# A change to a kernel

A Trainium2 kernel in Tile. Each change is traced through the code before it is run; then its result is given, and at the end why.

## The inputs

From the reference program:

~~~python
kernel_name = 'mk_xattn_ffn_d4_seqx_r8_94c0ba'
~~~

The reference program's inputs, by name, type and shape:

~~~text
x: float32 [32, 64, 128]
ctx_1024: float32 [32, 64, 128]
L0_xattn_ln1_g: float32 [128]
L0_xattn_ln1_b: float32 [128]
L0_xattn_ln2_g: float32 [128]
L0_xattn_ln2_b: float32 [128]
L0_xattn_Wq: float32 [128, 1024]
L0_xattn_Wkv: float32 [128, 2048]
L0_xattn_Wo: float32 [1024, 128]
L0_ffn_ln_gamma: float32 [128]
L0_ffn_ln_beta: float32 [128]
L0_ffn_fc1_q: int32 [128, 512]
L0_ffn_fc1_scales: float32 [1, 512]
L0_ffn_fc1_bias: float32 [512]
L0_ffn_fc2_q: int32 [512, 128]
L0_ffn_fc2_scales: float32 [4, 128]
L0_ffn_fc2_bias: float32 [128]
L1_xattn_Wq: float32 [128, 128]
L1_xattn_bq: float32 [128]
L1_xattn_Wk: float32 [128, 128]
L1_xattn_bk: float32 [128]
L1_xattn_Wv: float32 [128, 128]
L1_xattn_bv: float32 [128]
L1_xattn_Wo: float32 [128, 128]
L1_xattn_bo: float32 [128]
L1_ffn_w_r1: float32 [128, 32]
L1_ffn_b_r1: float32 [32]
L1_ffn_w_r2: float32 [32, 8]
L1_ffn_b_r2: float32 [8]
L1_ffn_w_h1: float32 [128, 32]
L1_ffn_b_h1: float32 [32]
L1_ffn_w_h2: float32 [32, 1]
L1_ffn_b_h2: float32 [1]
L1_ffn_expert_w1: float32 [8, 256, 64]
L1_ffn_expert_b1: float32 [8, 64]
L1_ffn_expert_w2: float32 [8, 64, 384]
L1_ffn_expert_b2: float32 [8, 384]
L1_ffn_w_s1: float32 [256, 64]
L1_ffn_b_s1: float32 [64]
L1_ffn_w_s2: float32 [64, 384]
L1_ffn_b_s2: float32 [384]
L1_ffn_shared_weight: float32 []
L1_ffn_w_f1: float32 [128, 256]
L1_ffn_b_f1: float32 [256]
L1_ffn_w_f2: float32 [256, 128]
L1_ffn_b_f2: float32 [128]
L1_ffn_integration_weight: float32 [128]
L1_ffn_mu: float32 [128]
L2_xattn_Wq: float32 [128, 128]
L2_xattn_bq: float32 [128]
L2_xattn_Wk: float32 [128, 128]
L2_xattn_bk: float32 [128]
L2_xattn_Wv: float32 [128, 128]
L2_xattn_bv: float32 [128]
L2_xattn_Wo: float32 [128, 128]
L2_xattn_bo: float32 [128]
L2_ffn_W_in: float32 [128, 512]
L2_ffn_b_in: float32 [512]
L2_ffn_W_out: float32 [512, 128]
L2_ffn_b_out: float32 [128]
L3_xattn_Wq: float32 [128, 128]
L3_xattn_bq: float32 [128]
L3_xattn_Wk: float32 [128, 128]
L3_xattn_bk: float32 [128]
L3_xattn_Wv: float32 [128, 128]
L3_xattn_bv: float32 [128]
L3_xattn_Wo: float32 [128, 128]
L3_xattn_bo: float32 [128]
L3_ffn_gate_w: float32 [8, 128]
L3_ffn_weight: float32 [8, 128, 128]
~~~

## The kernel

This version passes the check below.

~~~python
import math
from contextlib import ExitStack
from types import SimpleNamespace
import numpy as np
import concourse.bass as bass
import concourse.tile as tile
from concourse import bass_isa, mybir
from concourse._compat import with_exitstack
from concourse.masks import make_identity
F32 = mybir.dt.float32
I32 = mybir.dt.int32
AF = mybir.ActivationFunctionType
ALU = mybir.AluOpType
AX = mybir.AxisListType
P = 128
NT = 16
NG = 4
GT = 4
GN = GT * P
UT = 2
UN = UT * P
S = 64
EPS = 1e-5
NEG = -1.0e30
ROUND = 12582912.0
DT = 0.1
NE = 9
COLS = [
    ("L0_xattn_ln1_g", 1), ("L0_xattn_ln1_b", 1), ("L0_xattn_ln2_g", 1), ("L0_xattn_ln2_b", 1),
    ("L0_ffn_ln_gamma", 1), ("L0_ffn_ln_beta", 1), ("L0_ffn_fc1_bias", 4), ("L0_ffn_fc2_bias", 1),
    ("L1_xattn_bq", 1), ("L1_xattn_bk", 1), ("L1_xattn_bv", 1), ("L1_xattn_bo", 1),
    ("L1_ffn_b_r1", 1), ("L1_ffn_b_r2", 1), ("L1_ffn_b_h1", 1), ("L1_ffn_w_h2", 1), ("L1_ffn_b_h2", 1),
    ("L1_ffn_expert_b1", 4), ("L1_ffn_b_s1", 1), ("L1_ffn_expert_b2", 24), ("L1_ffn_b_s2", 3),
    ("L1_ffn_shared_weight", 1), ("L1_ffn_b_f1", 2), ("L1_ffn_b_f2", 1),
    ("L1_ffn_integration_weight", 1), ("L1_ffn_mu", 1),
    ("L2_xattn_bq", 1), ("L2_xattn_bk", 1), ("L2_xattn_bv", 1), ("L2_xattn_bo", 1),
    ("L2_ffn_b_in", 4), ("L2_ffn_b_out", 1),
    ("L3_xattn_bq", 1), ("L3_xattn_bk", 1), ("L3_xattn_bv", 1), ("L3_xattn_bo", 1),
]
COL_AT = {}
for _name, _n in COLS:
    COL_AT[_name] = sum(n for _, n in COLS[: len(COL_AT)])
NCOL = sum(n for _, n in COLS)
SINGLE = ("L1_ffn_b_h2", "L1_ffn_shared_weight")
def col(K, name, i=0):
    at = COL_AT[name] + i
    return K.cols[:, at : at + 1]
def wide(K, shape, name):
    return K.ps.tile(shape, F32, tag="wide", name=name, bufs=3)
def narrow(K, shape, name):
    return K.ps.tile(shape, F32, tag="narrow", name=name, bufs=2)
def ln_stats(K, pool, xg):
    nc = K.nc
    n = xg.shape[1]
    st = pool.tile([P, n, 6], F32, name="ln_st")
    mv = pool.tile([P, n, 2], F32, name="ln_mv")
    for t in range(n):
        nc.vector.bn_stats(st[:, t, :], xg[:, t, :])
        nc.vector.bn_aggr(mv[:, t, :], st[:, t, :])
    rs = pool.tile([P, n], F32, name="ln_rs")
    nc.vector.tensor_scalar(rs, mv[:, :, 1], EPS, None, ALU.add)
    rstd = pool.tile([P, n], F32, name="ln_rstd")
    nc.gpsimd.tensor_tensor(rstd, rs, K.neghalf.to_broadcast([P, n]), ALU.pow)
    return mv, rstd
def ln_twice(K, pool, mv, rstd):
    nc = K.nc
    v2 = pool.tile([P, GT], F32, name="ln_v2")
    nc.vector.tensor_tensor(v2, mv[:, :, 1], rstd, ALU.mult)
    nc.vector.tensor_tensor(v2, v2, rstd, ALU.mult)
    nc.vector.tensor_scalar(v2, v2, EPS, None, ALU.add)
    r2 = pool.tile([P, GT], F32, name="ln_r2")
    nc.gpsimd.tensor_tensor(r2, v2, K.neghalf.to_broadcast([P, GT]), ALU.pow)
    nc.vector.tensor_tensor(r2, r2, rstd, ALU.mult)
    return r2
def ln_apply(K, out, xg, mv, rstd):
    for t in range(xg.shape[1]):
        K.nc.vector.tensor_scalar(
            out[:, t, :], xg[:, t, :], mv[:, t, 0:1], rstd[:, t : t + 1], ALU.subtract, ALU.mult
        )
def normed(K, pool, xg, name):
    mv, rstd = ln_stats(K, pool, xg)
    xn = pool.tile(list(xg.shape), F32, name=name)
    ln_apply(K, xn, xg, mv, rstd)
    return xn
def turned(K, src, name):
    ps = narrow(K, [P, src.shape[1] * P], name)
    for t in range(src.shape[1]):
        K.nc.tensor.transpose(ps[:, t * P : (t + 1) * P], src[:, t, :], K.ident)
    return ps
def softmax(K, pool, src, mask, n, k, sub_engine, name):
    nc = K.nc
    e = pool.tile([P, n, k], F32, name=f"{name}_e")
    if mask is not None:
        nc.vector.tensor_tensor(e, src, mask.unsqueeze(1).to_broadcast([P, n, k]), ALU.add)
        src = e
    nm = pool.tile([P, n], F32, name=f"{name}_nm")
    nc.vector.tensor_reduce(nm, src, AX.X, ALU.max, negate=True)
    sub_engine.tensor_tensor(e, src, nm.unsqueeze(2).to_broadcast([P, n, k]), ALU.add)
    nc.scalar.activation(e, e, AF.Exp)
    rs = pool.tile([P, n], F32, name=f"{name}_rs")
    nc.vector.tensor_reduce(rs, e, AX.X, ALU.add)
    nc.vector.reciprocal(rs, rs)
    return e, rs
def bias_row(K, pool, terms, name):
    nc = K.nc
    ps = narrow(K, [P, P], f"{name}_ps")
    for i, (vec, mat) in enumerate(terms):
        nc.tensor.matmul(
            ps, vec.to_broadcast([P, P]), mat, start=(i == 0), stop=(i == len(terms) - 1)
        )
    row = pool.tile([P, P], F32, name=name)
    nc.vector.tensor_copy(row, ps)
    return row
def top2(K, pool, lg, below, name):
    nc = K.nc
    n = lg.shape[1]
    full = [P, n, 8]
    hots, tops = [], []
    for i in range(2):
        m = pool.tile([P, n], F32, name=f"{name}_m{i}")
        nc.vector.tensor_reduce(m, lg, AX.X, ALU.max)
        s = pool.tile(full, F32, name=f"{name}_s{i}")
        nc.vector.tensor_tensor(s, lg, m.unsqueeze(2).to_broadcast(full), ALU.is_equal)
        nc.vector.tensor_tensor(s, s, K.rank.unsqueeze(1).to_broadcast(full), ALU.mult)
        ms = pool.tile([P, n], F32, name=f"{name}_ms{i}")
        nc.vector.tensor_reduce(ms, s, AX.X, ALU.max)
        hot = pool.tile(full, F32, name=f"{name}_hot{i}")
        nc.vector.tensor_tensor(hot, s, ms.unsqueeze(2).to_broadcast(full), ALU.is_equal)
        if i == 0:
            rest = pool.tile(full, F32, name=f"{name}_rest")
            nc.vector.scalar_tensor_tensor(rest, hot, below, lg, ALU.mult, ALU.add)
            lg = rest
        hots.append(hot)
        tops.append(m)
    return hots, tops
def constants(K, pool):
    nc = K.nc
    K.ident = pool.tile([P, P], F32, name="ident")
    make_identity(nc, K.ident)
    K.neghalf = pool.tile([P, 1], F32, name="neghalf")
    nc.vector.memset(K.neghalf, -0.5)
    K.pair_mask = pool.tile([P, P], F32, name="pair_mask")
    nc.vector.memset(K.pair_mask, NEG)
    for b in range(2):
        nc.vector.memset(K.pair_mask[b * S : (b + 1) * S, b * S : (b + 1) * S], 0.0)
    K.causal = pool.tile([P, S], F32, name="causal")
    K.outside = pool.tile([P, S], F32, name="outside")
    nc.gpsimd.memset(K.causal, 0.0)
    nc.gpsimd.memset(K.outside, 0.0)
    for b in range(2):
        half = slice(b * S, (b + 1) * S)
        nc.gpsimd.affine_select(
            out=K.causal[half, :], in_=K.causal[half, :], compare_op=ALU.is_ge, fill=NEG,
            base=0, pattern=[[-1, S]], channel_multiplier=1,
        )
        for sign in (1, -1):
            nc.gpsimd.affine_select(
                out=K.outside[half, :], in_=K.outside[half, :], compare_op=ALU.is_ge, fill=1.0,
                base=16, pattern=[[-sign, S]], channel_multiplier=sign,
            )
    K.head = pool.tile([P, 16], F32, name="head")
    nc.gpsimd.memset(K.head, 1.0)
    nc.gpsimd.affine_select(
        out=K.head, in_=K.head, compare_op=ALU.is_ge, fill=0.0,
        base=0, pattern=[[-8, 16]], channel_multiplier=1,
    )
    nc.gpsimd.affine_select(
        out=K.head, in_=K.head, compare_op=ALU.is_ge, fill=0.0,
        base=7, pattern=[[8, 16]], channel_multiplier=-1,
    )
    K.parity = pool.tile([P, P], F32, name="parity")
    nc.vector.memset(K.parity, 0.0)
    by_head = K.parity.rearrange("p (j r d) -> p j r d", r=2, d=8)
    for r in range(2):
        nc.vector.memset(by_head[r * S : (r + 1) * S, :, r, :], 1.0)
    K.rank = pool.tile([P, 8], F32, name="rank")
    for e in range(8):
        nc.vector.memset(K.rank[:, e : e + 1], float(8 - e))
def context(K):
    K.ctxT = []
    for g in range(NG):
        ps = turned(K, K.ctx[g], "ctx_ps")
        ct = K.const.tile([P, GN], F32, name=f"ctxT{g}")
        K.nc.scalar.copy(ct, ps)
        K.ctxT.append(ct)
def l0_xattn(K):
    with (
        K.tc.tile_pool(name="l0x_g", bufs=2, reuse_waits="tile") as gp,
        K.tc.tile_pool(name="l0x_t", bufs=2, reuse_waits="tile") as tp,
    ):
        for g in range(NG):
            nc = K.nc
            xg = K.x[g]
            kv = gp.tile([P, 2 * GT, 2 * S], F32, name="kv")
            cn = normed(K, gp, K.ctx[g], "cn")
            ps = turned(K, cn, "cn_ps")
            nc.vector.tensor_scalar(
                kv[:, :, 0:S], ps.rearrange("p (b s) -> p b s", s=S),
                col(K, "L0_xattn_ln1_g"), col(K, "L0_xattn_ln1_b"), ALU.mult, ALU.add,
            )
            mv, rstd = ln_stats(K, gp, xg)
            r12 = ln_twice(K, gp, mv, rstd)
            lat = gp.tile([P, GT, P], F32, name="lat")
            ln_apply(K, lat, xg, mv, r12)
            ps = turned(K, lat, "lat_ps")
            nc.vector.tensor_scalar(
                kv[:, :, S : 2 * S], ps.rearrange("p (b s) -> p b s", s=S),
                col(K, "L0_xattn_ln2_g"), col(K, "L0_xattn_ln2_b"), ALU.mult, ALU.add,
            )
            for t in range(GT):
                l0_xattn_tile(K, tp, kv[:, 2 * t : 2 * t + 2, :], xg[:, t, :])
def l0_xattn_tile(K, tp, kv, x):
    nc = K.nc
    qT = tp.tile([P, 8, P], F32, name="qT")
    ps = wide(K, [P, 8, P], "q_ps")
    for c in range(8):
        nc.tensor.matmul(
            ps[:, c, :].rearrange("p (b s) -> p b s", s=S),
            K.Wq[:, c * P : (c + 1) * P], kv[:, :, S : 2 * S], start=True, stop=True,
        )
    nc.scalar.activation(qT, ps, AF.Copy, scale=1.0 / math.sqrt(64.0))
    kT = tp.tile([P, 8, 2 * P], F32, name="kT")
    kvf = kv.rearrange("p b s -> p (b s)")
    for hf in range(2):
        ps = wide(K, [P, 4, 2 * P], "k_ps")
        for j in range(4):
            c = hf * 4 + j
            nc.tensor.matmul(
                ps[:, j, :], K.Wkv[:, c * P : (c + 1) * P], kvf, start=True, stop=True
            )
        nc.scalar.copy(kT[:, hf * 4 : hf * 4 + 4, :], ps)
    vs = []
    for b in range(2):
        ps = wide(K, [P, 1024], "v_ps")
        for n in range(2):
            nc.tensor.matmul(
                ps[:, n * 512 : (n + 1) * 512], kv[:, b, :],
                K.Wkv[:, 1024 + n * 512 : 1024 + (n + 1) * 512], start=True, stop=True,
            )
        v = tp.tile([P, 1024], F32, name=f"v{b}")
        nc.vector.tensor_copy(v, ps)
        vs.append(v)
    o = tp.tile([P, 16, S], F32, name="o")
    for hf in range(2):
        ps = wide(K, [P, 2, 4, P], "s_ps")
        for j in range(4):
            for r in range(2):
                rows = slice(r * S, (r + 1) * S)
                for b in range(2):
                    nc.tensor.matmul(
                        ps[b * S : (b + 1) * S, r, j, :],
                        qT[rows, hf * 4 + j, b * S : (b + 1) * S],
                        kT[rows, hf * 4 + j, b * P : (b + 1) * P],
                        start=True, stop=True,
                    )
        e, rs = softmax(K, tp, ps.rearrange("p r j k -> p (r j) k"), None, 8, P, nc.vector, "s0")
        ps = wide(K, [P, 8, P], "p_ps")
        for i in range(8):
            nc.tensor.transpose(ps[:, i, :], e[:, i, :], K.ident)
        pT = tp.tile([P, 8, P], F32, name="pT")
        nc.scalar.copy(pT, ps)
        po = narrow(K, [P, 4, 2, S], "o_ps")
        for j in range(4):
            for r in range(2):
                h = (hf * 4 + j) * 2 + r
                for b in range(2):
                    nc.tensor.matmul(
                        po[b * S : (b + 1) * S, j, r, :],
                        pT[:, r * 4 + j, b * S : (b + 1) * S],
                        vs[b][:, h * S : (h + 1) * S],
                        start=True, stop=True,
                    )
        nc.vector.tensor_tensor(
            o[:, hf * 8 : hf * 8 + 8, :].rearrange("p (j r) d -> p j r d", r=2), po,
            rs.rearrange("p (r j) -> p j r", r=2).unsqueeze(3).to_broadcast([P, 4, 2, S]), ALU.mult,
        )
    ps = wide(K, [P, 8, P], "oT_ps")
    for c in range(8):
        nc.tensor.transpose(ps[:, c, :], o[:, 2 * c : 2 * c + 2, :].rearrange("p h d -> p (h d)"), K.ident)
    oT = tp.tile([P, 8, P], F32, name="oT")
    nc.scalar.copy(oT, ps)
    ps = narrow(K, [P, P], "wo_ps")
    for c in range(8):
        nc.tensor.matmul(ps, oT[:, c, :], K.Wo[:, c, :], start=(c == 0), stop=(c == 7))
    nc.vector.tensor_tensor(x, ps, x, ALU.add)
def l0_ffn(K):
    nc = K.nc
    with (
        K.tc.tile_pool(name="l0f_w", bufs=1, reuse_waits="tile") as wp,
        K.tc.tile_pool(name="l0f", bufs=2, reuse_waits="tile") as gp,
    ):
        w1 = wp.tile([P, 512], F32, name="w1")
        nc.vector.tensor_scalar(w1, K.fc1_q, -128.0, None, ALU.add)
        nc.vector.tensor_tensor(w1, w1, K.fc1_s, ALU.mult)
        w2 = wp.tile([P, 4, P], F32, name="w2")
        nc.vector.tensor_scalar(w2, K.fc2_q, -128.0, 0.5, ALU.add, ALU.mult)
        nc.vector.tensor_tensor(w2, w2, K.fc2_s, ALU.mult)
        b2 = bias_row(K, wp, [(col(K, "L0_ffn_fc2_bias"), K.ident)], "b2")
        nc.vector.tensor_scalar(b2, b2, 0.5, None, ALU.mult)
        for g in range(NG):
            xg = K.x[g]
            mv, rstd = ln_stats(K, gp, xg)
            r12 = ln_twice(K, gp, mv, rstd)
            xn = gp.tile([P, GT, P], F32, name="xn")
            ln_apply(K, xn, xg, mv, rstd)
            h = gp.tile([P, GT, P], F32, name="h")
            ln_apply(K, h, xg, mv, r12)
            ps = turned(K, h, "h_ps")
            hT = gp.tile([P, GN], F32, name="hT")
            nc.vector.tensor_scalar(
                hT, ps, col(K, "L0_ffn_ln_gamma"), col(K, "L0_ffn_ln_beta"), ALU.mult, ALU.add
            )
            yT = gp.tile([P, 4, GN], F32, name="yT")
            for c in range(4):
                ps = wide(K, [P, GN], "y_ps")
                nc.tensor.matmul(ps, w1[:, c * P : (c + 1) * P], hT, start=True, stop=True)
                nc.scalar.activation(yT[:, c, :], ps, AF.Silu, bias=col(K, "L0_ffn_fc1_bias", c))
            nc.gpsimd.tensor_tensor(xn, xn, b2.unsqueeze(1).to_broadcast([P, GT, P]), ALU.add)
            nc.gpsimd.tensor_tensor(xg, xg, xn, ALU.add)
            ps = narrow(K, [P, GT, P], "z_ps")
            for t in range(GT):
                for c in range(4):
                    nc.tensor.matmul(
                        ps[:, t, :], yT[:, c, t * P : (t + 1) * P], w2[:, c, :],
                        start=(c == 0), stop=(c == 3),
                    )
            nc.vector.tensor_tensor(xg, ps, xg, ALU.add)
def l1_xattn(K):
    nc = K.nc
    w = K.w["L1_xattn"]
    with (
        K.tc.tile_pool(name="l1x_w", bufs=1, reuse_waits="tile") as wp,
        K.tc.tile_pool(name="l1x", bufs=2, reuse_waits="tile") as gp,
    ):
        bo = bias_row(K, wp, [(col(K, "L1_xattn_bv"), w["Wo"]), (col(K, "L1_xattn_bo"), K.ident)], "l1_bo")
        for g in range(NG):
            xg = K.x[g]
            qn = normed(K, gp, xg, "qn")
            ps = turned(K, qn, "qn_ps")
            qnT = gp.tile([P, GN], F32, name="qnT")
            nc.scalar.copy(qnT, ps)
            ps = wide(K, [P, GN], "q1_ps")
            nc.tensor.matmul(ps, w["Wq"], qnT, start=True, stop=True)
            qT = gp.tile([P, GN], F32, name="q1T")
            nc.vector.tensor_scalar(
                qT, ps, col(K, "L1_xattn_bq"), 1.0 / math.sqrt(128.0), ALU.add, ALU.mult
            )
            ps = wide(K, [P, GN], "k1_ps")
            nc.tensor.matmul(ps, w["Wk"], K.ctxT[g], start=True, stop=True)
            kT = gp.tile([P, GN], F32, name="k1T")
            nc.scalar.activation(kT, ps, AF.Identity, bias=col(K, "L1_xattn_bk"))
            ps = wide(K, [P, GT, P], "v1_ps")
            for t in range(GT):
                nc.tensor.matmul(
                    ps[:, t, :], K.ctxT[g][:, t * P : (t + 1) * P], w["Wv"], start=True, stop=True
                )
            v = gp.tile([P, GT, P], F32, name="v1")
            nc.scalar.copy(v, ps)
            ps = narrow(K, [P, GT, P], "s1_ps")
            for t in range(GT):
                cols = slice(t * P, (t + 1) * P)
                nc.tensor.matmul(ps[:, t, :], qT[:, cols], kT[:, cols], start=True, stop=True)
            e, rs = softmax(K, gp, ps, K.pair_mask, GT, P, nc.vector, "s1")
            ps = turned(K, e, "p1_ps")
            pT = gp.tile([P, GN], F32, name="p1T")
            nc.scalar.copy(pT, ps)
            ps = narrow(K, [P, GT, P], "o1_ps")
            for t in range(GT):
                nc.tensor.matmul(ps[:, t, :], pT[:, t * P : (t + 1) * P], v[:, t, :], start=True, stop=True)
            o = gp.tile([P, GT, P], F32, name="o1")
            for t in range(GT):
                nc.vector.scalar_tensor_tensor(
                    o[:, t, :], ps[:, t, :], rs[:, t : t + 1], qn[:, t, :], ALU.mult, ALU.add
                )
            project(K, gp, o, w["Wo"], bo, xg)
def project(K, gp, o, wo, bo, xg):
    nc = K.nc
    ps = turned(K, o, "oT_ps")
    oT = gp.tile([P, GN], F32, name="prT")
    nc.scalar.copy(oT, ps)
    nc.gpsimd.tensor_tensor(xg, xg, bo.unsqueeze(1).to_broadcast([P, GT, P]), ALU.add)
    ps = narrow(K, [P, GT, P], "pr_ps")
    for t in range(GT):
        nc.tensor.matmul(ps[:, t, :], oT[:, t * P : (t + 1) * P], wo, start=True, stop=True)
    nc.vector.tensor_tensor(xg, ps, xg, ALU.add)
def l1_ffn(K):
    nc = K.nc
    with (
        K.tc.tile_pool(name="l1f_w", bufs=1, reuse_waits="tile") as wp,
        K.tc.tile_pool(name="l1f_s", bufs=2, reuse_waits="tile") as sp,
        K.tc.tile_pool(name="l1f_g", bufs=2, reuse_waits="tile") as gp,
        K.tc.tile_pool(name="l1f_e", bufs=2, reuse_waits="tile") as ep,
    ):
        C = SimpleNamespace(wp=wp, sp=sp, gp=gp, ep=ep)
        C.half = wp.tile([P, NCOL], F32, name="half_cols")
        nc.vector.tensor_scalar(C.half, K.cols, 0.5, None, ALU.mult)
        at = COL_AT["L1_ffn_shared_weight"]
        C.sw = wp.tile([P, 1], F32, name="sw")
        nc.scalar.activation(C.sw, C.half[:, at : at + 1], AF.Tanh)
        nc.vector.tensor_scalar(C.sw, C.sw, 0.5, 0.5, ALU.mult, ALU.add)
        C.rw = wp.tile([P, 1], F32, name="rw")
        nc.vector.tensor_scalar(C.rw, C.sw, -1.0, 1.0, ALU.mult, ALU.add)
        at = COL_AT["L1_ffn_b_r2"]
        C.br2 = bias_row(K, wp, [(K.cols[:, at : at + 1], K.ident)], "br2")
        for g in range(NG):
            for u in range(GT // UT):
                l1_ffn_unit(K, C, K.x[g][:, u * UT : (u + 1) * UT, :])
def l1_half(C, name, i=0):
    at = COL_AT[name] + i
    return C.half[:, at : at + 1]
def l1_expert(K, e):
    if e < 8:
        rows = slice((e % 2) * S, (e % 2) * S + S)
        return rows, e // 2, K.w2e[rows, e // 2, :], ("L1_ffn_expert_b2", 3 * e)
    rows = slice(0, S)
    return rows, 4, K.ws2[rows, :], ("L1_ffn_b_s2", 0)
def sum_experts(engine, t):
    engine.tensor_tensor(t[:, 0:4, :], t[:, 0:4, :], t[:, 4:8, :], ALU.add)
    engine.tensor_tensor(t[:, 0:2, :], t[:, 0:2, :], t[:, 2:4, :], ALU.add)
    engine.tensor_tensor(t[:, 0, :], t[:, 0, :], t[:, 1, :], ALU.add)
    engine.tensor_tensor(t[:, 0, :], t[:, 0, :], t[:, 8, :], ALU.add)
    return t[:, 0, :]
def l1_ffn_unit(K, C, xg):
    nc, sp, gp, ep = K.nc, C.sp, C.gp, C.ep
    xn = normed(K, gp, xg, "xf")
    ps = turned(K, xn, "xf_ps")
    xT = gp.tile([P, UN], F32, name="xT")
    nc.vector.tensor_copy(xT, ps)
    ps = narrow(K, [32, UN], "r_ps")
    nc.tensor.matmul(ps, K.w_r1, xT, start=True, stop=True)
    hr = gp.tile([32, UN], F32, name="hr")
    nc.scalar.activation(hr, ps, AF.Gelu, bias=col(K, "L1_ffn_b_r1")[0:32, :])
    ps = narrow(K, [P, UT, 8], "lg_ps")
    for t in range(UT):
        nc.tensor.matmul(ps[:, t, :], hr[:, t * P : (t + 1) * P], K.w_r2, start=True, stop=True)
    full = [P, UT, 8]
    lg = sp.tile(full, F32, name="lg")
    nc.vector.tensor_tensor(lg, ps, C.br2[:, 0:8].unsqueeze(1).to_broadcast(full), ALU.add)
    nm = sp.tile([P, UT], F32, name="lg_nm")
    nc.vector.tensor_reduce(nm, lg, AX.X, ALU.max, negate=True)
    nc.vector.tensor_tensor(lg, lg, nm.unsqueeze(2).to_broadcast(full), ALU.add)
    nc.scalar.activation(lg, lg, AF.Exp)
    (hot1, hot2), (p1, p2) = top2(K, sp, lg, -2.0, "rt")
    nc.vector.tensor_tensor(p1, p1, p2, ALU.add)
    nc.vector.reciprocal(p1, p1)
    nc.vector.tensor_scalar(p1, p1, C.rw, None, ALU.mult)
    nc.vector.tensor_tensor(hot1, hot1, hot2, ALU.add)
    nc.vector.tensor_tensor(hot1, hot1, lg, ALU.mult)
    wt = sp.tile([P, UT, NE], F32, name="wt")
    nc.vector.tensor_tensor(wt[:, :, 0:8], hot1, p1.unsqueeze(2).to_broadcast(full), ALU.mult)
    nc.vector.tensor_copy(wt[:, :, 8], C.sw.to_broadcast([P, UT]))
    wb = ep.tile([P, NE, UN], F32, name="wb")
    for e in range(NE):
        ps = narrow(K, [P, UN], "wb_ps")
        for t in range(UT):
            nc.tensor.matmul(
                ps[:, t * P : (t + 1) * P], wt[:, t, e : e + 1].to_broadcast([P, P]), K.ident,
                start=True, stop=True,
            )
        nc.scalar.copy(wb[:, e, :], ps)
    vT = None
    for it in range(2):
        hT = gp.tile([P, 5, UN], F32, name="hT")
        parts = [xT] if vT is None else [xT, vT]
        for c in range(5):
            m = P if c < 4 else S
            ps = narrow(K, [P, UN], "h1_ps")
            for k, part in enumerate(parts):
                w1 = K.w1e[:, k, c * P : (c + 1) * P] if c < 4 else K.ws1[:, k, :]
                nc.tensor.matmul(ps[:m, :], w1, part, start=(k == 0), stop=(k == len(parts) - 1))
            b1 = col(K, "L1_ffn_expert_b1", c) if c < 4 else col(K, "L1_ffn_b_s1")
            nc.scalar.activation(hT[:m, c, :], ps[:m, :], AF.Gelu, bias=b1[:m, :])
        ab = ep.tile([P, NE, UN], F32, name="ab")
        be = ep.tile([P, NE, UN], F32, name="be")
        tg = ep.tile([P, NE, UN], F32, name="tg")
        ta = ep.tile([P, NE, UN], F32, name="ta") if it else None
        for e in range(NE):
            rows, c, w2, (bias, at) = l1_expert(K, e)
            ps = wide(K, [P, 2, UN], "bg_ps")
            for i in range(2):
                nc.tensor.matmul(
                    ps[:, i, :], w2[:, (1 + i) * P : (2 + i) * P], hT[rows, c, :], start=True, stop=True
                )
            nc.vector.tensor_scalar(be[:, e, :], ps[:, 0, :], col(K, bias, at + 1), 0.0, ALU.add, ALU.max)
            nc.scalar.activation(ab[:, e, :], ps[:, 0, :], AF.Abs, bias=col(K, bias, at + 1))
            nc.scalar.activation(tg[:, e, :], ps[:, 1, :], AF.Tanh, bias=l1_half(C, bias, at + 2), scale=0.5)
            if it:
                ps = narrow(K, [P, UN], "a_ps")
                nc.tensor.matmul(ps, w2[:, 0:P], hT[rows, c, :], start=True, stop=True)
                nc.scalar.activation(ta[:, e, :], ps, AF.Tanh, bias=l1_half(C, bias, at), scale=0.5)
        nc.scalar.activation(ab, ab, AF.Exp, scale=-1.0)
        nc.scalar.activation(ab, ab, AF.Ln, bias=1.0)
        nc.vector.tensor_tensor(be, be, ab, ALU.add)
        err = gp.tile([P, UN], F32, name="err")
        nc.vector.tensor_scalar(err, xT, col(K, "L1_ffn_mu"), None, ALU.subtract)
        step = gp.tile([P, UN], F32, name="step")
        xnext = gp.tile([P, UN], F32, name="xnext")
        if it == 0:
            nc.vector.tensor_tensor(ab, be, wb, ALU.mult)
            nc.vector.scalar_tensor_tensor(tg, tg, 1.0, ab, ALU.add, ALU.mult)
            s2 = sum_experts(nc.vector, tg)
            nc.vector.tensor_tensor(step, s2, err, ALU.mult)
            nc.vector.scalar_tensor_tensor(xnext, step, -0.5 * DT, xT, ALU.mult, ALU.add)
            s1 = sum_experts(nc.gpsimd, ab)
            vT = gp.tile([P, UN], F32, name="vT")
            nc.vector.scalar_tensor_tensor(vT, s1, -1.0, err, ALU.mult, ALU.mult)
        else:
            nc.vector.scalar_tensor_tensor(tg, tg, 1.0, wb, ALU.add, ALU.mult)
            nc.vector.scalar_tensor_tensor(ta, ta, 1.0, tg, ALU.add, ALU.mult)
            nc.vector.tensor_tensor(be, be, tg, ALU.mult)
            s1 = sum_experts(nc.gpsimd, ta)
            s2 = sum_experts(nc.vector, be)
            nc.vector.tensor_tensor(step, s2, err, ALU.mult)
            nc.vector.scalar_tensor_tensor(xnext, step, -0.5 * DT, xT, ALU.mult, ALU.add)
            nc.vector.tensor_tensor(step, s1, vT, ALU.mult)
            nc.vector.scalar_tensor_tensor(xnext, step, 0.25 * DT, xnext, ALU.mult, ALU.add)
        ps = narrow(K, [32, UN], "h_ps")
        nc.tensor.matmul(ps, K.w_h1, xnext, start=True, stop=True)
        hh = gp.tile([32, UN], F32, name="hh")
        nc.scalar.activation(hh, ps, AF.Gelu, bias=col(K, "L1_ffn_b_h1")[0:32, :])
        ps = narrow(K, [P, UN], "halt_ps")
        nc.tensor.matmul(ps, col(K, "L1_ffn_w_h2")[0:32, :].to_broadcast([32, P]), hh, start=True, stop=True)
        halt = gp.tile([P, UN], F32, name="halt")
        nc.scalar.activation(halt, ps, AF.Tanh, bias=l1_half(C, "L1_ffn_b_h2"), scale=0.5)
        f1 = gp.tile([P, 2, UN], F32, name="f1")
        for c in range(2):
            ps = narrow(K, [P, UN], "f1_ps")
            nc.tensor.matmul(ps, K.w_f1[:, c * P : (c + 1) * P], xnext, start=True, stop=True)
            nc.scalar.activation(f1[:, c, :], ps, AF.Gelu, bias=col(K, "L1_ffn_b_f1", c))
        ps = narrow(K, [P, UN], "f2_ps")
        for c in range(2):
            nc.tensor.matmul(ps, K.w_f2[:, c, :], f1[:, c, :], start=(c == 0), stop=(c == 1))
        ref = gp.tile([P, UN], F32, name="ref")
        nc.vector.tensor_scalar(
            ref, ps, col(K, "L1_ffn_b_f2"), l1_half(C, "L1_ffn_integration_weight"), ALU.add, ALU.mult
        )
        nc.vector.scalar_tensor_tensor(ref, halt, 1.0, ref, ALU.add, ALU.mult)
        xi = gp.tile([P, UN], F32, name="xi")
        nc.vector.tensor_tensor(xi, xT, ref, ALU.add)
        xT = xi
    ps = narrow(K, [P, UT, P], "xo_ps")
    for t in range(UT):
        nc.tensor.transpose(ps[:, t, :], xT[:, t * P : (t + 1) * P], K.ident)
    nc.vector.tensor_tensor(xg, ps, xg, ALU.add)
def heads_xattn(K, block, mask):
    nc = K.nc
    w = K.w[f"{block}_xattn"]
    with (
        K.tc.tile_pool(name=f"{block}x_w", bufs=1, reuse_waits="tile") as wp,
        K.tc.tile_pool(name=f"{block}x", bufs=2, reuse_waits="tile") as gp,
        K.tc.tile_pool(name=f"{block}x_t", bufs=2, reuse_waits="tile") as tp,
    ):
        bo = bias_row(
            K, wp, [(col(K, f"{block}_xattn_bv"), w["Wo"]), (col(K, f"{block}_xattn_bo"), K.ident)], "hx_bo"
        )
        for g in range(NG):
            xg = K.x[g]
            qn = normed(K, gp, xg, "hqn")
            ps = turned(K, qn, "hqn_ps")
            qnT = gp.tile([P, GN], F32, name="hqnT")
            nc.scalar.copy(qnT, ps)
            ps = wide(K, [P, GN], "hq_ps")
            nc.tensor.matmul(ps, w["Wq"], qnT, start=True, stop=True)
            qT = gp.tile([P, GN], F32, name="hqT")
            nc.vector.tensor_scalar(
                qT, ps, col(K, f"{block}_xattn_bq"), 1.0 / math.sqrt(8.0), ALU.add, ALU.mult
            )
            ps = wide(K, [P, GN], "hk_ps")
            nc.tensor.matmul(ps, w["Wk"], K.ctxT[g], start=True, stop=True)
            kT = gp.tile([P, GN], F32, name="hkT")
            nc.scalar.activation(kT, ps, AF.Identity, bias=col(K, f"{block}_xattn_bk"))
            twice = gp.tile([P, 2 * GT, 2, S], F32, name="ctx2")
            nc.gpsimd.tensor_copy(
                twice,
                K.ctxT[g].rearrange("p (b s) -> p b s", s=S).unsqueeze(2).to_broadcast([P, 2 * GT, 2, S]),
            )
            vb = gp.tile([P, 2 * GT, P], F32, name="hvb")
            for hf in range(2):
                ps = narrow(K, [P, GT, P], "hv_ps")
                for i in range(GT):
                    both = twice[:, hf * GT + i, :, :].rearrange("p r s -> p (r s)")
                    nc.tensor.matmul(ps[:, i, :], both, w["Wv"], start=True, stop=True)
                nc.vector.tensor_tensor(
                    vb[:, hf * GT : (hf + 1) * GT, :], ps,
                    K.parity.unsqueeze(1).to_broadcast([P, GT, P]), ALU.mult,
                )
            o = gp.tile([P, GT, P], F32, name="ho")
            for t in range(GT):
                ps = wide(K, [P, 16, S], "hs_ps")
                for b in range(2):
                    cols = slice((2 * t + b) * S, (2 * t + b + 1) * S)
                    kb = tp.tile([P, 16, S], F32, name=f"kb{b}")
                    nc.gpsimd.tensor_tensor(
                        kb, kT[:, cols].unsqueeze(1).to_broadcast([P, 16, S]),
                        K.head.unsqueeze(2).to_broadcast([P, 16, S]), ALU.mult,
                    )
                    for n in range(2):
                        nc.tensor.matmul(
                            ps[b * S : (b + 1) * S, n * 8 : (n + 1) * 8, :], qT[:, cols],
                            kb[:, n * 8 : (n + 1) * 8, :], start=True, stop=True,
                        )
                e, rs = softmax(K, tp, ps, mask, 16, S, nc.vector, "hs")
                ps = wide(K, [P, 8, P], "hp_ps")
                for j in range(8):
                    nc.tensor.transpose(
                        ps[:, j, :], e[:, 2 * j : 2 * j + 2, :].rearrange("p h k -> p (h k)"), K.ident
                    )
                pT = tp.tile([P, 8, P], F32, name="hpT")
                nc.scalar.copy(pT, ps)
                po = narrow(K, [P, P], "ho_ps")
                for b in range(2):
                    for j in range(8):
                        nc.tensor.matmul(
                            po[b * S : (b + 1) * S, j * 16 : (j + 1) * 16],
                            pT[:, j, b * S : (b + 1) * S],
                            vb[:, 2 * t + b, j * 16 : (j + 1) * 16],
                            start=True, stop=True,
                        )
                nc.vector.tensor_tensor(
                    o[:, t, :].rearrange("p (h d) -> p h d", d=8),
                    po.rearrange("p (h d) -> p h d", d=8),
                    rs.unsqueeze(2).to_broadcast([P, 16, 8]), ALU.mult,
                )
            project(K, gp, o, w["Wo"], bo, xg)
def l2_xattn(K):
    heads_xattn(K, "L2", K.causal)
def l3_xattn(K):
    heads_xattn(K, "L3", K.outside)
def quantise(K, t, scale, inverse, top):
    nc = K.nc
    nc.vector.tensor_scalar(t, t, scale, ROUND, ALU.mult, ALU.add)
    nc.vector.tensor_scalar(t, t, ROUND, float(top), ALU.subtract, ALU.min)
    nc.vector.tensor_scalar(t, t, float(-top - 1), inverse, ALU.max, ALU.mult)
def scales(K, pool, amax, n, top, name):
    nc = K.nc
    nc.vector.tensor_scalar(amax, amax, 1e-8, None, ALU.max)
    sc = pool.tile([P, n], F32, name=f"{name}_sc")
    nc.vector.reciprocal(sc, amax)
    nc.vector.tensor_scalar(sc, sc, float(top), None, ALU.mult)
    inv = pool.tile([P, n], F32, name=f"{name}_inv")
    nc.vector.reciprocal(inv, sc)
    return sc, inv
def global_amax(K, pool, per_group, name):
    nc = K.nc
    one = pool.tile([P, 1], F32, name=f"{name}_one")
    nc.vector.tensor_reduce(one, per_group, AX.X, ALU.max)
    out = pool.tile([P, 1], F32, name=f"{name}_all")
    nc.gpsimd.partition_all_reduce(out, one, P, bass_isa.ReduceOp.max)
    return out
def l2_ffn(K):
    nc = K.nc
    with (
        K.tc.tile_pool(name="l2f_w", bufs=1, reuse_waits="tile") as wp,
        K.tc.tile_pool(name="l2f", bufs=2, reuse_waits="tile") as gp,
    ):
        for t, name in ((K.W_inT, "wi"), (K.W_out, "wo")):
            amax = wp.tile([P, 4], F32, name=f"{name}_amax")
            nc.vector.tensor_reduce(amax, t, AX.X, ALU.max, apply_absolute_value=True)
            sc, inv = scales(K, wp, amax, 4, 127, name)
            for c in range(4):
                quantise(K, t[:, c, :], sc[:, c : c + 1], inv[:, c : c + 1], 127)
        w_in = wp.tile([P, 512], F32, name="w_in")
        ps = narrow(K, [P, 512], "wi_ps")
        for c in range(4):
            nc.tensor.transpose(ps[:, c * P : (c + 1) * P], K.W_inT[:, c, :], K.ident)
        nc.vector.tensor_copy(w_in, ps)
        bo = bias_row(K, wp, [(col(K, "L2_ffn_b_out"), K.ident)], "l2_bo")
        am = wp.tile([P, NG], F32, name="x_am")
        xns = []
        for g in range(NG):
            mv, rstd = ln_stats(K, gp, K.x[g])
            xn = wp.tile([P, GT, P], F32, name=f"l2_xn{g}")
            ln_apply(K, xn, K.x[g], mv, rstd)
            nc.vector.tensor_reduce(am[:, g : g + 1], xn, AX.XY, ALU.max, apply_absolute_value=True)
            nc.gpsimd.tensor_tensor(K.x[g], K.x[g], bo.unsqueeze(1).to_broadcast([P, GT, P]), ALU.add)
            xns.append(xn)
        sc, inv = scales(K, wp, global_amax(K, wp, am, "x"), 1, 32767, "x")
        am = wp.tile([P, NG], F32, name="h_am")
        hs = []
        for g in range(NG):
            quantise(K, xns[g], sc, inv, 32767)
            ps = turned(K, xns[g], "xq_ps")
            xT = gp.tile([P, GN], F32, name="xqT")
            nc.scalar.copy(xT, ps)
            h = wp.tile([P, 4, GN], F32, name=f"l2_h{g}")
            for c in range(4):
                ps = wide(K, [P, GN], "l2h_ps")
                nc.tensor.matmul(ps, w_in[:, c * P : (c + 1) * P], xT, start=True, stop=True)
                nc.scalar.activation(h[:, c, :], ps, AF.Gelu, bias=col(K, "L2_ffn_b_in", c))
            nc.vector.tensor_reduce(am[:, g : g + 1], h, AX.XY, ALU.max, apply_absolute_value=True)
            hs.append(h)
        sc, inv = scales(K, wp, global_amax(K, wp, am, "h"), 1, 32767, "h")
        for g in range(NG):
            ps = narrow(K, [P, GT, P], "l2o_ps")
            quantise(K, hs[g], sc, inv, 32767)
            for t in range(GT):
                for c in range(4):
                    nc.tensor.matmul(
                        ps[:, t, :], hs[g][:, c, t * P : (t + 1) * P], K.W_out[:, c, :],
                        start=(c == 0), stop=(c == 3),
                    )
            nc.vector.tensor_tensor(K.x[g], ps, K.x[g], ALU.add)
def l3_ffn(K):
    nc = K.nc
    full = [P, GT, 8]
    with (
        K.tc.tile_pool(name="l3f", bufs=2, reuse_waits="tile") as gp,
        K.tc.tile_pool(name="l3f_t", bufs=2, reuse_waits="tile") as tp,
    ):
        for g in range(NG):
            xg = K.x[g]
            xn = normed(K, gp, xg, "l3_xn")
            ps = turned(K, xn, "l3_ps")
            xT = gp.tile([P, GN], F32, name="l3_xT")
            nc.scalar.copy(xT, ps)
            ps = narrow(K, full, "l3_lg")
            for t in range(GT):
                nc.tensor.matmul(ps[:, t, :], xT[:, t * P : (t + 1) * P], K.gate, start=True, stop=True)
            lg = gp.tile(full, F32, name="l3_lgs")
            nc.vector.tensor_copy(lg, ps)
            (hot1, hot2), (m1, m2) = top2(K, gp, lg, NEG, "l3t")
            e2 = gp.tile([P, GT], F32, name="l3_e2")
            nc.vector.tensor_tensor(e2, m2, m1, ALU.subtract)
            nc.scalar.activation(e2, e2, AF.Exp)
            den = gp.tile([P, GT], F32, name="l3_den")
            nc.vector.tensor_scalar(den, e2, 1.0, None, ALU.add)
            nc.vector.reciprocal(den, den)
            nc.vector.tensor_tensor(hot2, hot2, e2.unsqueeze(2).to_broadcast(full), ALU.mult)
            nc.vector.tensor_tensor(hot1, hot1, hot2, ALU.add)
            nc.vector.tensor_tensor(hot1, hot1, den.unsqueeze(2).to_broadcast(full), ALU.mult)
            for t in range(GT):
                ps = wide(K, [P, 8, P], "l3_eo")
                for n in range(2):
                    nc.tensor.matmul(
                        ps[:, n * 4 : (n + 1) * 4, :].rearrange("p e h -> p (e h)"),
                        xT[:, t * P : (t + 1) * P], K.W3[:, n * 512 : (n + 1) * 512], start=True, stop=True,
                    )
                y = tp.tile([P, 8, P], F32, name="l3_y")
                nc.vector.tensor_tensor(
                    y, ps, hot1[:, t, :].unsqueeze(2).to_broadcast([P, 8, P]), ALU.mult
                )
                nc.gpsimd.tensor_tensor(y[:, 0:4, :], y[:, 0:4, :], y[:, 4:8, :], ALU.add)
                nc.gpsimd.tensor_tensor(y[:, 0:2, :], y[:, 0:2, :], y[:, 2:4, :], ALU.add)
                nc.vector.tensor_tensor(y[:, 0, :], y[:, 0, :], y[:, 1, :], ALU.add)
                nc.vector.tensor_tensor(xg[:, t, :], xg[:, t, :], y[:, 0, :], ALU.add)
FIRST = [l0_xattn, l0_ffn]
LATER = [l1_xattn, l1_ffn, l2_xattn, l2_ffn, l3_xattn, l3_ffn]
@with_exitstack
def fused_kernel(ctx: ExitStack, tc: tile.TileContext, ins: dict, out: bass.AP):
    nc = tc.nc
    K = SimpleNamespace(nc=nc, tc=tc, w={})
    const = K.const = ctx.enter_context(tc.tile_pool(name="const", bufs=1))
    K.ps = ctx.enter_context(tc.tile_pool(name="ps", bufs=2, space=bass.MemoryType.PSUM))
    def load(pool, name, shape, src, dt=F32):
        t = pool.tile(shape, dt, name=name)
        nc.sync.dma_start(t, src)
        return t
    def tokens(ap, g):
        return ap[g * GN : (g + 1) * GN, :].rearrange("(t p) d -> p t d", p=P)
    K.x = [None] * NG
    K.ctx = [None] * NG
    with tc.tile_pool(name="first", bufs=1) as first:
        K.x[0] = load(const, "x0", [P, GT, P], tokens(ins["x"], 0))
        K.ctx[0] = load(first, "ctx0", [P, GT, P], tokens(ins["ctx_1024"], 0))
        K.cols = load(const, "cols", [P, NCOL], ins["cols"])
        K.Wq = load(first, "Wq", [P, 1024], ins["L0_xattn_Wq"])
        K.Wkv = load(first, "Wkv", [P, 2048], ins["L0_xattn_Wkv"])
        K.Wo = load(first, "Wo", [P, 8, P], ins["L0_xattn_Wo"].rearrange("(c p) d -> p c d", p=P))
        for g in range(1, NG):
            K.x[g] = load(const, f"x{g}", [P, GT, P], tokens(ins["x"], g))
            K.ctx[g] = load(first, f"ctx{g}", [P, GT, P], tokens(ins["ctx_1024"], g))
        K.fc1_q = load(first, "fc1_q", [P, 512], ins["L0_ffn_fc1_q"], I32)
        K.fc1_s = load(first, "fc1_s", [P, 512], ins["L0_ffn_fc1_scales"].partition_broadcast(P))
        K.fc2_q = load(first, "fc2_q", [P, 4, P], ins["L0_ffn_fc2_q"].rearrange("(c p) d -> p c d", p=P), I32)
        K.fc2_s = load(first, "fc2_s", [P, 4, P], ins["L0_ffn_fc2_scales"].partition_broadcast(P))
        def attention(block):
            K.w[f"{block}_xattn"] = {
                n: load(const, f"{block}_{n}", [P, P], ins[f"{block}_xattn_{n}"]) for n in ("Wq", "Wk", "Wv", "Wo")
            }
        def chunks(ap):
            return ap.rearrange("(c p) n -> p c n", p=P)
        attention("L1")
        K.w_r1 = load(const, "w_r1", [P, 32], ins["L1_ffn_w_r1"])
        K.w_r2 = load(const, "w_r2", [32, 8], ins["L1_ffn_w_r2"])
        K.w1e = load(const, "w1e", [P, 2, 512], chunks(ins["L1_ffn_expert_w1"]))
        K.ws1 = load(const, "ws1", [P, 2, S], chunks(ins["L1_ffn_w_s1"]))
        K.w2e = load(const, "w2e", [P, 4, 384], chunks(ins["L1_ffn_expert_w2"]))
        K.ws2 = load(const, "ws2", [S, 384], ins["L1_ffn_w_s2"])
        K.w_h1 = load(const, "w_h1", [P, 32], ins["L1_ffn_w_h1"])
        K.w_f1 = load(const, "w_f1", [P, 256], ins["L1_ffn_w_f1"])
        K.w_f2 = load(const, "w_f2", [P, 2, P], chunks(ins["L1_ffn_w_f2"]))
        attention("L2")
        K.W_inT = load(const, "W_inT", [P, 4, P], chunks(ins["L2_ffn_W_in"]))
        K.W_out = load(const, "W_out", [P, 4, P], chunks(ins["L2_ffn_W_out"]))
        attention("L3")
        K.gate = load(const, "gate", [P, 8], ins["L3_ffn_gate_w"])
        K.W3 = load(const, "W3", [P, 1024], ins["L3_ffn_weight"])
        constants(K, const)
        context(K)
        for layer in FIRST:
            layer(K)
    for layer in LATER:
        layer(K)
    for g in range(NG):
        nc.sync.dma_start(tokens(out, g), K.x[g])
def _arranged(inputs):
    a = {k: np.asarray(v) for k, v in inputs.items()}
    rows = []
    for name, n in COLS:
        v = a[name].reshape(-1)
        if name in SINGLE:
            v = np.broadcast_to(v, (P,))
        full = np.zeros((n * P,), np.float32)
        full[: v.size] = v
        rows.append(full.reshape(n, P))
    out = {"cols": np.concatenate(rows).T}
    for name in ("x", "ctx_1024"):
        out[name] = a[name].reshape(NT * P, P)
    for name in (
        "L0_xattn_Wq", "L0_xattn_Wkv", "L0_xattn_Wo", "L0_ffn_fc1_q", "L0_ffn_fc2_q", "L0_ffn_fc2_scales",
        "L1_ffn_w_r1", "L1_ffn_w_r2", "L1_ffn_w_s1", "L1_ffn_w_s2", "L1_ffn_w_h1", "L1_ffn_w_f1", "L1_ffn_w_f2",
        "L2_ffn_W_out",
    ):
        out[name] = a[name]
    out["L0_ffn_fc1_scales"] = a["L0_ffn_fc1_scales"].reshape(-1)
    for block in ("L1", "L2", "L3"):
        for n in ("Wq", "Wk", "Wv", "Wo"):
            out[f"{block}_xattn_{n}"] = a[f"{block}_xattn_{n}"].T
    out["L1_ffn_expert_w1"] = a["L1_ffn_expert_w1"].transpose(1, 0, 2).reshape(2 * P, 512)
    out["L1_ffn_expert_w2"] = a["L1_ffn_expert_w2"].reshape(512, 384)
    out["L2_ffn_W_in"] = a["L2_ffn_W_in"].T
    out["L3_ffn_gate_w"] = a["L3_ffn_gate_w"].T
    out["L3_ffn_weight"] = a["L3_ffn_weight"].transpose(1, 0, 2).reshape(P, 8 * P)
    return {k: np.ascontiguousarray(v) for k, v in out.items()}
def kernel(**inputs):
    import concourse.bacc as _bacc
    from concourse.bass_utils import run_bass_kernel_spmd as _run
    nc = _bacc.Bacc("TRN2", target_bir_lowering=False, num_devices=1)
    arrays = {f"in_{k}": v for k, v in _arranged(inputs).items()}
    ins = {
        k[3:]: nc.dram_tensor(k, v.shape, mybir.dt.from_np(v.dtype), kind="ExternalInput").ap()
        for k, v in arrays.items()
    }
    out = nc.dram_tensor("out", (NT * P, P), F32, kind="ExternalOutput").ap()
    with tile.TileContext(nc) as tc:
        fused_kernel(tc, ins, out)
    r = _run(nc, [arrays], core_ids=[0])
    return r.results[0]["out"].reshape(32, S, P)
~~~

## The check

Each version is built for the chip and then run in the instruction-level simulator with its race detector on. The run must end, and the outputs must be finite and agree with the reference within bounds. A version can fail by a data race, a semaphore race, a deadlock, NaN or inf, wrong values, a read of memory that it has not written, or a refusal by the build. The simulator fills memory that was never written with NaN and refuses most reads of bytes that still belong to an earlier tile. Tile gives a tile its slot at its first write; tiles of one tag take their slots in the order in which the code first writes them, while other ready work may be reordered; a deadlock over slots is found when the kernel is built. The race detector takes semaphore waits and drains, with what follows from them, as order. Queue order serves between TensorE's matmuls and transposes, except in the row-tile case below; on another engine it does not order a compute instruction's write after an earlier compute instruction's read, whatever the distance. It also counts as data races, when nothing orders them, two engines on one PSUM bank and 32-partition quadrant, reads included; two matmuls from different row tiles of one tiling mode into one bank and quadrant; and two Pool instructions in which different Q7 cores both read or both write the same 16 partitions, the cores being counted from each operand's start partition. A wait on an engine's compute instruction covers its earlier compute instructions. Most reads of SBUF or PSUM bytes last written under another tensor's name are refused, padding included.

## Change 1, to the kernel above

~~~diff
--- before.py
+++ after.py
@@ -49,6 +49,22 @@
     return K.ps.tile(shape, F32, tag="wide", name=name, bufs=3)
 def narrow(K, shape, name):
     return K.ps.tile(shape, F32, tag="narrow", name=name, bufs=2)
+def interleave(units, depth=2):
+    units = iter(units)
+    running = []
+    while True:
+        while len(running) < depth:
+            unit = next(units, None)
+            if unit is None:
+                break
+            running.append(unit)
+            if next(unit, StopIteration) is StopIteration:
+                running.remove(unit)
+        if not running:
+            return
+        for unit in list(running):
+            if next(unit, StopIteration) is StopIteration:
+                running.remove(unit)
 def ln_stats(K, pool, xg):
     nc = K.nc
     n = xg.shape[1]
@@ -188,29 +204,32 @@
         K.tc.tile_pool(name="l0x_g", bufs=2, reuse_waits="tile") as gp,
         K.tc.tile_pool(name="l0x_t", bufs=2, reuse_waits="tile") as tp,
     ):
-        for g in range(NG):
-            nc = K.nc
-            xg = K.x[g]
-            kv = gp.tile([P, 2 * GT, 2 * S], F32, name="kv")
-            cn = normed(K, gp, K.ctx[g], "cn")
-            ps = turned(K, cn, "cn_ps")
-            nc.vector.tensor_scalar(
-                kv[:, :, 0:S], ps.rearrange("p (b s) -> p b s", s=S),
-                col(K, "L0_xattn_ln1_g"), col(K, "L0_xattn_ln1_b"), ALU.mult, ALU.add,
-            )
-            mv, rstd = ln_stats(K, gp, xg)
-            r12 = ln_twice(K, gp, mv, rstd)
-            lat = gp.tile([P, GT, P], F32, name="lat")
-            ln_apply(K, lat, xg, mv, r12)
-            ps = turned(K, lat, "lat_ps")
-            nc.vector.tensor_scalar(
-                kv[:, :, S : 2 * S], ps.rearrange("p (b s) -> p b s", s=S),
-                col(K, "L0_xattn_ln2_g"), col(K, "L0_xattn_ln2_b"), ALU.mult, ALU.add,
-            )
-            for t in range(GT):
-                l0_xattn_tile(K, tp, kv[:, 2 * t : 2 * t + 2, :], xg[:, t, :])
-def l0_xattn_tile(K, tp, kv, x):
-    nc = K.nc
+        interleave(l0_xattn_tile(K, gp, tp, g, t) for g in range(NG) for t in range(GT))
+def l0_xattn_inputs(K, gp, g):
+    nc = K.nc
+    xg = K.x[g]
+    kv = gp.tile([P, 2 * GT, 2 * S], F32, name="kv")
+    cn = normed(K, gp, K.ctx[g], "cn")
+    ps = turned(K, cn, "cn_ps")
+    nc.vector.tensor_scalar(
+        kv[:, :, 0:S], ps.rearrange("p (b s) -> p b s", s=S),
+        col(K, "L0_xattn_ln1_g"), col(K, "L0_xattn_ln1_b"), ALU.mult, ALU.add,
+    )
+    mv, rstd = ln_stats(K, gp, xg)
+    r12 = ln_twice(K, gp, mv, rstd)
+    lat = gp.tile([P, GT, P], F32, name="lat")
+    ln_apply(K, lat, xg, mv, r12)
+    ps = turned(K, lat, "lat_ps")
+    nc.vector.tensor_scalar(
+        kv[:, :, S : 2 * S], ps.rearrange("p (b s) -> p b s", s=S),
+        col(K, "L0_xattn_ln2_g"), col(K, "L0_xattn_ln2_b"), ALU.mult, ALU.add,
+    )
+    return kv
+def l0_xattn_tile(K, gp, tp, g, t):
+    nc = K.nc
+    if t == 0:
+        K.kv = l0_xattn_inputs(K, gp, g)
+    kv, x = K.kv[:, 2 * t : 2 * t + 2, :], K.x[g][:, t, :]
     qT = tp.tile([P, 8, P], F32, name="qT")
     ps = wide(K, [P, 8, P], "q_ps")
     for c in range(8):
@@ -240,6 +259,7 @@
         v = tp.tile([P, 1024], F32, name=f"v{b}")
         nc.vector.tensor_copy(v, ps)
         vs.append(v)
+    yield
     o = tp.tile([P, 16, S], F32, name="o")
     for hf in range(2):
         ps = wide(K, [P, 2, 4, P], "s_ps")
@@ -254,11 +274,13 @@
                         start=True, stop=True,
                     )
         e, rs = softmax(K, tp, ps.rearrange("p r j k -> p (r j) k"), None, 8, P, nc.vector, "s0")
+        yield
         ps = wide(K, [P, 8, P], "p_ps")
         for i in range(8):
             nc.tensor.transpose(ps[:, i, :], e[:, i, :], K.ident)
         pT = tp.tile([P, 8, P], F32, name="pT")
         nc.scalar.copy(pT, ps)
+        yield
         po = narrow(K, [P, 4, 2, S], "o_ps")
         for j in range(4):
             for r in range(2):
@@ -274,11 +296,13 @@
             o[:, hf * 8 : hf * 8 + 8, :].rearrange("p (j r) d -> p j r d", r=2), po,
             rs.rearrange("p (r j) -> p j r", r=2).unsqueeze(3).to_broadcast([P, 4, 2, S]), ALU.mult,
         )
+    yield
     ps = wide(K, [P, 8, P], "oT_ps")
     for c in range(8):
         nc.tensor.transpose(ps[:, c, :], o[:, 2 * c : 2 * c + 2, :].rearrange("p h d -> p (h d)"), K.ident)
     oT = tp.tile([P, 8, P], F32, name="oT")
     nc.scalar.copy(oT, ps)
+    yield
     ps = narrow(K, [P, P], "wo_ps")
     for c in range(8):
         nc.tensor.matmul(ps, oT[:, c, :], K.Wo[:, c, :], start=(c == 0), stop=(c == 7))
@@ -402,9 +426,9 @@
         nc.vector.tensor_scalar(C.rw, C.sw, -1.0, 1.0, ALU.mult, ALU.add)
         at = COL_AT["L1_ffn_b_r2"]
         C.br2 = bias_row(K, wp, [(K.cols[:, at : at + 1], K.ident)], "br2")
-        for g in range(NG):
-            for u in range(GT // UT):
-                l1_ffn_unit(K, C, K.x[g][:, u * UT : (u + 1) * UT, :])
+        interleave(
+            l1_ffn_unit(K, C, K.x[g][:, u * UT : (u + 1) * UT, :]) for g in range(NG) for u in range(GT // UT)
+        )
 def l1_half(C, name, i=0):
     at = COL_AT[name] + i
     return C.half[:, at : at + 1]
@@ -458,6 +482,7 @@
                 start=True, stop=True,
             )
         nc.scalar.copy(wb[:, e, :], ps)
+    yield
     vT = None
     for it in range(2):
         hT = gp.tile([P, 5, UN], F32, name="hT")
@@ -470,6 +495,7 @@
                 nc.tensor.matmul(ps[:m, :], w1, part, start=(k == 0), stop=(k == len(parts) - 1))
             b1 = col(K, "L1_ffn_expert_b1", c) if c < 4 else col(K, "L1_ffn_b_s1")
             nc.scalar.activation(hT[:m, c, :], ps[:m, :], AF.Gelu, bias=b1[:m, :])
+        yield
         ab = ep.tile([P, NE, UN], F32, name="ab")
         be = ep.tile([P, NE, UN], F32, name="be")
         tg = ep.tile([P, NE, UN], F32, name="tg")
@@ -488,6 +514,7 @@
                 ps = narrow(K, [P, UN], "a_ps")
                 nc.tensor.matmul(ps, w2[:, 0:P], hT[rows, c, :], start=True, stop=True)
                 nc.scalar.activation(ta[:, e, :], ps, AF.Tanh, bias=l1_half(C, bias, at), scale=0.5)
+        yield
         nc.scalar.activation(ab, ab, AF.Exp, scale=-1.0)
         nc.scalar.activation(ab, ab, AF.Ln, bias=1.0)
         nc.vector.tensor_tensor(be, be, ab, ALU.add)
@@ -514,6 +541,7 @@
             nc.vector.scalar_tensor_tensor(xnext, step, -0.5 * DT, xT, ALU.mult, ALU.add)
             nc.vector.tensor_tensor(step, s1, vT, ALU.mult)
             nc.vector.scalar_tensor_tensor(xnext, step, 0.25 * DT, xnext, ALU.mult, ALU.add)
+        yield
         ps = narrow(K, [32, UN], "h_ps")
         nc.tensor.matmul(ps, K.w_h1, xnext, start=True, stop=True)
         hh = gp.tile([32, UN], F32, name="hh")
@@ -535,9 +563,10 @@
             ref, ps, col(K, "L1_ffn_b_f2"), l1_half(C, "L1_ffn_integration_weight"), ALU.add, ALU.mult
         )
         nc.vector.scalar_tensor_tensor(ref, halt, 1.0, ref, ALU.add, ALU.mult)
-        xi = gp.tile([P, UN], F32, name="xi")
+        xi = gp.tile([P, UN], F32, name="xi", bufs=4)
         nc.vector.tensor_tensor(xi, xT, ref, ALU.add)
         xT = xi
+        yield
     ps = narrow(K, [P, UT, P], "xo_ps")
     for t in range(UT):
         nc.tensor.transpose(ps[:, t, :], xT[:, t * P : (t + 1) * P], K.ident)
~~~

### Trace

1. Hunks in order.
- `interleave` is new: a Python driver of generators, depth 2. It touches no memory.
- `l0_xattn` now drives sixteen `l0_xattn_tile` units. The group preamble moves to `l0_xattn_inputs`, called at `t == 0`, with `kv` kept in `K.kv`. Pools `l0x_g` and `l0x_t` keep bufs=2.
- `l0_xattn_tile` gets yields: after the v copies, after each softmax, after each `pT` copy, after the hf loop, after `oT`.
- `l1_ffn` drives eight `l1_ffn_unit` generators.
- `l1_ffn_unit` gets yields: after `wb`, after `hT`, after the expert loop, after `xnext`, after `xT = xi`. Tag `xi` goes to bufs=4.

2. How does `interleave` order the pieces? Trip 1: `running` is empty, so A is appended and runs to its first yield, then B does the same. The `for` then steps A, then B. Each yield returns None, and only exhaustion returns `StopIteration`, so no piece is dropped. Within a kernel section all units have equal piece counts: L0 has 1 + 4 + 1 + 1 = 7 yields and 8 pieces, L1 has 1 + 2·4 = 9 yields and 10 pieces. So A and B end in the same `for` round, B after A. `list(running)` guards the removal during the loop. Then C and D start. The order is strict pairs: (0,0)+(0,1), (0,2)+(0,3), (1,0)+(1,1), and at the end (3,2)+(3,3). The last trip finds `units` exhausted, `running` empty, and returns. The driving happens inside both `with` blocks, so the pools are open.

3. Does a unit see the wrong `K.kv`? Unit (0,0) sets it in its first piece. Unit (0,1) starts next and slices `K.kv[:, 2:4, :]`. Units (0,2) and (0,3) slice 4:6 and 6:8. Unit (1,0) sets the new value only after (0,3) has ended. Each unit also binds `kv, x` locally in its first piece. The generator expression evaluates `g` and `t` when the unit is made, so no late value leaks in. Tag `kv` has two slots, and group 2's tile comes after every reader of group 0.

4. Could layer norm of `x[g]` see updated rows? `l0_xattn_inputs` reads all of `K.x[g]` in the first piece of (g,0). The first write is `nc.vector.tensor_tensor(x, ps, x, ALU.add)` in (g,0)'s last piece, and it touches column block t of the same g alone. The value order is as before.

5. L0 working tags, two slots each, walked in code order.
- `qT`, `kT`, `v0`, `v1`, `o`: one per unit. A and B fill two slots, and C comes after A's last reader.
- `s0_e`: A0, B0 in piece 2; the transposes read them in piece 3; A1 is first written in piece 4. A0's readers are all earlier in the code.
- `s0_rs`: is A0 still needed when A1 is made? Piece 4 of A first runs the `po` multiply, which reads A0, and then enters hf=1, where softmax makes A1. B0 stays live in the other slot until B's piece 4. Two slots suffice, and the oldest is always the one that is free.
- `pT`: A0, B0 in piece 3, read in piece 4; A1 in piece 5.
- `oT`: A, B, read in the next piece.

No tile needs a slot whose release comes later in the code, so no cycle over slots forms.

6. Is a PSUM tile held across a yield? `s_ps` is last read by softmax's `sub_engine.tensor_tensor`, before the yield. `p_ps` and `oT_ps` are copied out before theirs, and `po` is read before the next hf. Three wide tiles at 4 KiB and two narrow at 2 KiB take 6 + 2 = 8 banks, unchanged. All accumulation groups, such as `wo_ps` with c = 0..7, open and close inside one piece, in one tile, so another unit's `start=True` clears no bits of theirs.

7. Row tiles: `s_ps[.., r, j, :]` puts r=0 and r=1 a whole 512-word bank apart, so rows 0–63 and 64–127 do not share a bank. In the L1 experts, parity of `e` changes the row tile, but each `e` has its own `bg_ps`. A reused slot is taken after its Vector and Scalar readers, which themselves follow the matmuls. At the A/B seam A's e=8 and B's e=0 both use rows 0–63 in separate tiles anyway.

8. L1 tags through a pair.
- `wb`: live from piece 1 through the second iteration. A and B hold both slots, and C starts after both.
- `xT`: read by `xi` in piece 5 of it=0; A and B only. `vT`: likewise one per unit.
- `hT`: A0, B0 in piece 2, read in piece 3; A1 in piece 6.
- `ab`, `be`, `tg`: A0, B0 made in piece 3, finished in piece 4; A1 made in piece 7. `ta` exists only for it=1.
- `err`, `step`, `xnext`: made in piece 4. `vT` consumes `err` there, and `xnext` is read in piece 5. A1 comes in piece 8.
- `xi`: A0, B0 in piece 5. A0 is live until piece 9, when A1 is written from it. At that point A0, B0, A1 are live, three tiles, so two slots would have failed. With four, A1 and B1 get free slots, and C0 reuses A0's after the last read.
- `sp` tags and `wt` begin and end in piece 1.

9. Does `xi` overflow SBUF? It grows by 2 × 1024 B. The persistent pool is about 48 KB, `l1f_e` is 5 × 9216 × 2 = 92160 B, `l1f_g` about 39 KB, the rest a few KB: near 182 KB against about 208 KiB. It fits with wide margin.

10. Are there new races on `x` or on Pool? A and B in L1 read and write disjoint halves of `xg`. `sum_experts(nc.gpsimd, ...)` works on each unit's own tile from partition 0 in every operand, so each Q7 core keeps its own partitions. Operand shapes and engines are unchanged. `hT` chunk 4 is written on 64 partitions and read on `slice(0, S)`.

11. Weighing: arithmetic is the same and only trace order differs. The riskiest access is the `xi` of the second iteration while both first-iteration `xi` are live; `xi = gp.tile([P, UN], F32, name="xi", bufs=4)` closes it. Next is `s0_rs`, closed by the `po` multiply preceding the next softmax. No fault is found, so the forecast is a pass.

Verdict before the run: it passes the check (chance of passing: 93 in 100).

### Result

The version passed the check.

## Why change 1 passed

A near version deadlocked:

~~~text
DeadlockException: Deadlock detected!
Tile xf_5254 (needed by I-5255, InstTensorScalarPtr from kernel.py::93) is waiting for a slot of tag 'xf' (without tag= or offset=, a tile's tag is its name) of pool 'l1f_g' (bufs=2); all of that tag's slots are held by xf_4518, xf_4614.
Tile ln_mv_5981 (needed by I-5983, InstBNStatsAggregate from kernel.py::75) is waiting for a slot of tag 'ln_mv' (without tag= or offset=, a tile's tag is its name) of pool 'l1f_g' (bufs=2); all of that tag's slots are held by ln_mv_5245, ln_mv_5341.
[cut]
~~~

From that version to this one:

~~~diff
--- before.py
+++ after.py
@@ -564,5 +564,5 @@
         )
         nc.vector.scalar_tensor_tensor(ref, halt, 1.0, ref, ALU.add, ALU.mult)
-        xi = gp.tile([P, UN], F32, name="xi")
+        xi = gp.tile([P, UN], F32, name="xi", bufs=4)
         nc.vector.tensor_tensor(xi, xT, ref, ALU.add)
         xT = xi
~~~

The place most easily broken is tag `xi` in `l1_ffn_unit`. Under `interleave` with `depth=2`, units A and B each write a first `xi` in their fifth piece. In the ninth piece A runs `nc.vector.tensor_tensor(xi, xT, ref, ALU.add)`, where `xT` is A's own first `xi`. At that write A's first, B's first and A's second are all needed at once, and B's first is not read for the last time until B's ninth piece. Three slots are the minimum.

With two slots, the instruction that would free A's first `xi` is the one that waits for a slot, and B's is held too. `xi = gp.tile([P, UN], F32, name="xi", bufs=4)` gives each of the four tiles of a pair its own slot.

The near version differs only in that `bufs=4` and deadlocked while being built. The printed part of its message names later waiters of the same pool, `xf_5254` behind `xf_4518, xf_4614` and `ln_mv_5981` behind `ln_mv_5245, ln_mv_5341`. They are likely downstream of the `xi` stall; a line naming `xi` is not printed. The deciding rule: a tile takes its slot at its first write, tiles of one tag in the order in which the code first writes them, and a held slot is freed only after its tile's last use, read or write.

The trace in hindsight. The forecast was right. Step 8 decided it, counting "A0, B0, A1 are live, three tiles, so two slots would have failed", and the near version's deadlock agrees. Recounted: 7 yields and 8 pieces in L0, 9 and 10 in L1; 8 PSUM banks; 2048 B of growth for `xi`; 92160 B for `l1f_e`; about 39 KB for `l1f_g`. The pass settles, for the simulator, the doubts on `s0_rs`, the row tiles, the PSUM slots and the space. A run on a chip is not run.

To carry over. When units of a loop are interleaved, count for each tag the tiles of all running units that are live at each first write, above all where a new tile is computed from the previous tile of the same tag.
